# A change to a kernel

A Trainium2 kernel in raw Bass. Each change is traced through the code before it is run; then its result is given, and at the end why.

## The inputs

From the reference program:

~~~python
kernel_name = 'mk_gps_d1_gnn_r8_841c73'
~~~

The reference program's inputs, by name, type and shape:

~~~text
x: float32 [6250, 256]
src: int32 [100000]
dst: int32 [100000]
L0_gnn_W_s: float32 [256, 256]
L0_gnn_W_t: float32 [256, 256]
L0_gnn_W_attn: float32 [1, 256]
L0_gnn_W_fc: float32 [256, 256]
L0_gnn_b_fc: float32 [256]
L0_mix_w_qkv: float32 [1536, 256]
L0_mix_w_out: float32 [256, 512]
L0_mix_b_out: float32 [256]
L0_ffn_gate_w: float32 [256, 8]
L0_ffn_gate_b: float32 [8]
L0_ffn_w1: float32 [8, 256, 1024]
L0_ffn_b1: float32 [8, 1024]
L0_ffn_w2: float32 [8, 1024, 256]
L0_ffn_b2: float32 [8, 256]
~~~

## The kernel

This version passes the check below. Parts that the changes do not touch are left out, as marked.

~~~python
import concourse.bass as bass
from concourse import mybir
from contextlib import ExitStack
F32 = mybir.dt.float32
I32 = mybir.dt.int32
U8 = mybir.dt.uint8
ALU = mybir.AluOpType
ACT = mybir.ActivationFunctionType
AX = mybir.AxisListType
P = 128
FLOAT_MAX = 3.4028234663852886e38
BIG = 1.0e30
# ... lines 13 to 17 left out
        self.eng, self.sem, self.base, self.n = eng, sem, 0, 0
    def enter(self, i, first, per_pass):
        self.start, self.per_pass = self.base + self.n, per_pass
        self.base, self.n = self.start + (i - first) * per_pass, 0
    def leave(self, passes):
        assert self.n == self.per_pass, (self.n, self.per_pass)
        self.base, self.n = self.start + passes * self.per_pass, 0
    def done(self, ins):
        self.n += 1
        return ins.then_inc(self.sem, 1)
    def wait(self, but=0):
        self.eng.wait_ge(self.sem, self.base + self.n - but)
    def hold(self, past):
        hold(self.eng, self.sem, self.base + self.n, past)
    def then(self, ins):
        self.done(ins)
        self.wait()
# ... lines 35 to 40 left out
        steps.done(v.scalar_tensor_tensor(out=scratch, in0=scratch, scalar=-0.5, in1=value, op0=ALU.mult, op1=ALU.mult))
    else:
        steps.done(v.scalar_tensor_tensor(out=out, in0=scratch, scalar=1.5, in1=out, op0=ALU.add, op1=ALU.mult))
# ... lines 44 to 47 left out
RSQRT_STEPS = 10
def wait(eng, sem, value):
    if not isinstance(value, int) or value > 0:
        eng.wait_ge(sem, value)
def hold(eng, sem, value, held):
    if not isinstance(value, int) or value > 0:
        eng.wait_ge(sem, value)
        eng.sem_inc(held, 1)
# ... lines 56 to 59 left out
def span(t, n):
    return slice(t, t + n) if isinstance(t, int) else bass.ds(t, n)
def graph_transformer_kernel(nc, x, src, dst, W_s, W_t, W_attn, W_fc, b_fc, w_qkv, w_out, b_out,
                             gate_w, gate_b, w1, b1, w2, b2, out):
    N, D = x.shape
    E = src.shape[0]
    NT = (N + P - 1) // P
    NP = NT * P
    TAIL = N - (NT - 1) * P
    PAD_NODE = N if TAIL < P else NP - 1
    HALF = 8
    PASS = 2 * HALF
    PASSES = (E + P * PASS - 1) // (P * PASS)
    ET = PASSES * PASS
    HALVES = 2 * PASSES
    EC = ET + PASS
    FULL_B = E // (P * P)
    FULL_T = E // P - FULL_B * P
    REST = E % P
    ZW = D + 2
    HEADS, DH = 8, 64
    INNER = HEADS * DH
    PAIRS = INNER // P
    NE, _, F = w1.shape
    FT = F // P
# ... lines 85 to 93 left out
    RING = 4
    GROUPS_W = 4
    GROUP_ROWS = P // GROUPS_W
    GROUP_EDGES = HALF * P // GROUPS_W
    ACCS = 4
    POOL = 13756
    ACC_ROWS = NP + P
    SHIFT = NP - N
    HSTEP = P // 2
    assert DC == 2 and NT == PASSES and 0 < SHIFT < 32
# ... lines 104 to 110 stand in the diff
    with ExitStack() as ctx:
        def sb(name, shape, dt=F32):
# ... lines 113 to 115 left out
        s_held = sem("held")
        psum = ctx.enter_context(nc.psum_tensor("psum", [P, 8, 512], F32))
        x_all = sb("x_all", [P, NT, D])
        xn_all = sb("xn_all", [P, DC, SHIFT + NP])
        edges = sb("edges", [P, 2, EC], I32)
        attr = sb("attr", [P, 3, EC])
        dst_f = sb("dst_f", [P, EC])
        score_all = sb("score_all", [P, EC])
        ident = sb("ident", [P, P])
# ... lines 125 to 128 left out
        count = sb("count", [P, P])
# ... lines 130 to 133 left out
        group_id = sb("group_id", [P, HALVES + 4])
        group_base = sb("group_base", [1, GROUPS_W * HALVES], I32)
# ... lines 136 to 145 left out
        tab_sum = sb("tab_sum", [P, NT])
        max_rsum = sb("max_rsum", [P, NT, 2])
        neg_max = sb("neg_max", [P, 2])
# ... lines 149 to 179 left out
        pair = m.take(4, 2)
# ... lines 181 to 187 left out
        headmean = m.take(DC, 2 * HEADS)
        hi_i = m.take(EC).bitcast(I32)
        raw_e = m.take(2, FULL_B + 1, P).bitcast(I32)
        raw_f = m.take(2, FULL_B + 1, P)
# ... lines 192 to 197 stand in the diff
        spans = m.take(GROUPS_W + 2)
        start = m.take(1)
        misfit = m.take(1)
        diagonal = kv_raw[:, 4:8, :].rearrange("p o c -> p (o c)")[:, 0:GROUPS_W * HALVES].rearrange("p (g k) -> p g k", k=HALVES)
# ... lines 202 to 204 left out
        s_fill, s_x, s_edges, s_w = sem("fills_done"), sem("x_loaded"), sem("edges_loaded"), sem("weights_loaded")
# ... lines 206 to 210 left out
        s_rf, s_et, s_ec = sem("raw_edges_float"), sem("edges_transposed"), sem("edges_copied")
# ... lines 212 to 228 left out
        with nc.Block() as block:
            @block.sync
            def _(sp):
                sp.wait_ge(s_fill, 2)
                for j, e in enumerate((src, dst)):
                    sp.dma_start(raw_e[:, j, 0:FULL_B, :], e[0:FULL_B * P * P].rearrange("(b p c) -> p b c", p=P, c=P)).then_inc(s_edges, 16)
                    sp.dma_start(raw_e[0:FULL_T, j, FULL_B, :], e[FULL_B * P * P:FULL_B * P * P + FULL_T * P].rearrange("(p c) -> p c", c=P)).then_inc(s_edges, 16)
                    sp.dma_start(raw_e[FULL_T:FULL_T + 1, j, FULL_B, 0:REST], e[E - REST:E].rearrange("(p c) -> p c", p=1)).then_inc(s_edges, 16)
# ... lines 237 to 245 left out
                sp.dma_start(gw[:, :, :], gate_w.rearrange("(c p) e -> p c e", p=P)).then_inc(s_w, 16)
                sp.dma_start(gb[:, :], gate_b.partition_broadcast(P)).then_inc(s_w, 16)
# ... lines 248 to 255 stand in the diff
                    for j in range(HALF // GROUPS_W):
                        sp.dma_start(by_place[j, :, :, :], lo_f[j:n:HALF // GROUPS_W, b, :]).then_inc(s_edges, 16)
                sp.wait_ge(s_fill, 4)
                sp.wait_ge(s_dve, 4)
                sp.dma_start(proj_t[NP:NP + P, :], zeros[:, 0:ZW]).then_inc(s_zt, 16)
# ... lines 261 to 291 left out
            def _(v):
                v.memset(x_all[96:P, NT - 1, :], 0.0).then_inc(s_fill, 1)
                v.memset(raw_e, PAD_NODE).then_inc(s_fill, 1)
                v.memset(xn_all[:, :, 0:SHIFT], 0.0)
                v.memset(proj[:, :, 1, D:ZW], 0.0).then_inc(s_fill, 1)
# ... lines 297 to 300 left out
                v.memset(zeros[:, 510:511].bitcast(I32), N).then_inc(s_fill, 1)
                dve.done(v.memset(score_all[:, :], 0.0))
                dve.done(v.memset(tab_max[:, :], -BIG))
                dve.done(v.memset(tab_sum[:, :], 0.0))
# ... lines 305 to 311 stand in the diff
                        dve.done(v.bn_stats(stats[:, k, :], at(x_all, t + k)))
                    dve.hold(s_held)
                    for k in range(n):
                        dve.done(v.bn_aggr(pair[:, k, :], stats[:, k, :]))
# ... lines 316 to 401 left out
                for q in range(GROUPS_W):
                    v.tensor_scalar(diagonal[0:HALVES, q, :], ident[0:HALVES, 0:HALVES], extremes[0:HALVES, 0, q:q + 1], None, ALU.mult).then_inc(s_ends, 1)
# ... lines 404 to 406 left out
                dve.done(v.memset(group_id[:, HALVES:], 0.0))
                dve.done(v.tensor_copy(group_base.rearrange("p (k g) -> p g k", g=GROUPS_W), bases[0:1, 0:GROUPS_W, :]))
# ... lines 409 to 414 stand in the diff
                for c in range(DC):
                    w = wkvT[:, c, :].rearrange("p (h d) -> p h d", d=DH)
                    dve.then(v.tensor_reduce(headmean[:, c, :], w, AX.X, ALU.add))
# ... lines 418 to 483 left out
            def _(act):
# ... lines 485 to 491 left out
                def take(t, slot):
                    wait(act, s_tp, t + 1)
                    wait(act, s_pj, t - 1)
                    act.copy(xn_cols(t), psum[:, 6 + slot, 0:D].rearrange("p (c j) -> p c j", j=P))
                    act.copy(xnT[:, slot, :], psum[:, 6 + slot, 0:D]).then_inc(s_xt, 1)
# ... lines 497 to 501 left out
                def size(t, slot):
                    wait(act, s_lin, 3 * t + 3)
                    for j in range(2):
                        act.activation(abs_out[:, 2 * slot + j, :], lin_out[:, 2 * slot + j, :], ACT.Abs,
                                       accum_out=bounds[:, span(t, 1), j:j + 1].rearrange("p a c -> p (a c)")).then_inc(s_bd, 1)
# ... lines 507 to 542 left out
        part = m.take(NT)
        s_idx, s_zin1, s_zin = sem("indices_ready"), [sem(f"proj_s_in{i}") for i in range(HALF // 2)], [sem(f"z_in{i}") for i in range(PASS)]
        s_lk, s_sc, s_row, s_top = sem("leaky_done"), sem("score_done"), sem("rows_broadcast"), sem("top_done")
        s_dif, s_exp, s_hot = sem("top_difference"), sem("exp_done"), sem("hot_ready")
# ... lines 547 to 566 stand in the diff
        x_mix = m.take(D)
        squares_w = m.take(2, INNER)
        k_mix = m.take(INNER)
        v_mix = m.take(INNER)
        head_sq = m.take(2, HEADS)
        head_var = m.take(2, HEADS)
        norm_w = m.take(HEADS)
        inv_w = m.take(HEADS)
        scratch_w = m.take(HEADS)
# ... lines 576 to 586 stand in the diff
        s_xt3, s_kv, s_sq, s_kc, s_nv, s_dots = sem("mix_x_ready"), sem("kv_ready"), sem("squares_done"), sem("keys_copied"), sem("values_ready"), sem("dots_added")
# ... lines 588 to 615 stand in the diff
                        hold(g, s_idx, k + 1, s_held)
                        LAG = HALF // 2
                        def first(u):
                            g.indirect_dma_start(z[:, HALF * h + u, :], None, node_tab, bass.IndirectOffsetOnAxis(
                                ap=idx[h][:, 0, u:u + 1], axis=0)).then_inc(s_zin1[u % LAG], 16)
                        def second(u):
                            hold(g, s_zin1[u % LAG], 16 * (2 * k + u // LAG + 1), s_held)
                            g.indirect_dma_start(z[:, HALF * h + u, :], None, proj_t, bass.IndirectOffsetOnAxis(
                                ap=idx[h][:, 1, u:u + 1], axis=0), compute_op=ALU.add).then_inc(s_zin[HALF * h + u], 16)
# ... lines 625 to 631 left out
                    with g.Fori(0, PASSES) as i:
                        half(i, 0)
                        half(i, 1)
# ... lines 635 to 674 stand in the diff
                        wait(act, s_zin[HALF * h + u], 16 * (i + 1))
                        wait(act, s_sc, T - 3)
                        act.activation(lk[:, u % 4, :], z[:, HALF * h + u, :], ACT.Relu, scale=1.0 - SLOPE).then_inc(s_lk, 1)
                    def copy_tables(i, h, b):
# ... lines 679 to 681 left out
                        act.copy(tabs[:, 2 * b:2 * b + 2, :], psum[:, 4 + b, 0:2 * TABW].rearrange("p (t c) -> p t c", c=TABW)).then_inc(s_ev, 1)
                    def merge_exps(k):
                        wait(act, s_df2, k + 1)
                        act.activation(tabs[:, :, 0:NT], tabs[:, :, 0:NT], ACT.Exp).then_inc(s_ex2, 1)
                        act.activation(scale_old, scale_old, ACT.Exp).then_inc(s_ex2, 1)
                    def half(i, h):
# ... lines 688 to 696 left out
                        act.activation(expo, expo, ACT.Exp).then_inc(s_exp, 1)
# ... lines 698 to 702 left out
                    for b in range(4):
                        copy_tables(PASSES, 0, b)
                    merge_exps(2 * PASSES)
            @block.tensor
# ... lines 707 to 736 stand in the diff
                        mm.then_inc(s_tab, 1)
                    def keys_or_values(i, j):
                        wait(pe, s_xt3, i + 1)
                        wait(pe, (s_kc, s_nv)[j], i)
                        for c in range(DC):
                            mm = pe.matmul(psum[:, 4 + j, :], x_mix[:, c * P:(c + 1) * P],
                                           wkvT[:, c, j * INNER:(j + 1) * INNER], start=(c == 0), stop=(c == DC - 1))
                        mm.then_inc(s_kv, 1)
                    def add_dots(i):
                        wait(pe, s_kc, i + 1)
                        wait(pe, s_nv, i + 1)
                        for q in range(PAIRS):
# ... lines 749 to 782 stand in the diff
                        pe.matmul(psum[:, 4 + b, 0:2 * TABW], zeros[:, 0:P], zeros[:, 0:2 * TABW], start=True, stop=True).then_inc(s_tab, 1)
                    def half(i, h):
                        k = 2 * i + h
                        for u in range(HALF):
                            T = HALF * k + u
                            wait(pe, s_sc, T + 1)
# ... lines 789 to 809 left out
            @block.vector
# ... lines 811 to 851 stand in the diff
                            wait(v, s_sq, 2 * HEADS * (i + 1))
                            v.tensor_scalar(head_var, head_sq, 1.0 / DH, LN_EPS, ALU.mult, ALU.add).then_inc(s_red, 1)
                        elif n == 1:
# ... lines 855 to 859 left out
                    def mix_values(i):
                        dve.wait()
# ... lines 862 to 901 stand in the diff
                                                    scalar=-float(HSTEP), in1=by_half, op0=ALU.mult, op1=ALU.add))
# ... lines 903 to 935 stand in the diff
                        c = span(PASS * i + HALF * h, HALF)
                        dve.done(v.tensor_copy(at3[h], attr[:, :, c]))
                        v.tensor_copy(idx[h], edges[:, :, c]).then_inc(s_idx, 1)
                    def merge(k):
# ... lines 940 to 960 left out
                    def half(i, h):
# ... lines 962 to 969 left out
                        lo = at3[h][:, 2, :].unsqueeze(2).to_broadcast([P, HALF, P])
                        hi = at3[h][:, 1, :].unsqueeze(2).to_broadcast([P, HALF, NT])
# ... lines 972 to 985 left out
                        hot = hi_hot[h][:, :, NT:2 * NT]
# ... lines 987 to 1011 left out
            def _(sp):
                def clear(rows):
# ... lines 1014 to 1045 stand in the diff
                with sp.Else():
                    for a in range(ACCS):
# ... lines 1048 to 1080 left out
        LAST_STEP = HALVES + 24
# ... lines 1082 to 1137 left out
        s_idx, s_mr = sem("row_indices_ready"), sem("max_rsum_stored")
# ... lines 1139 to 1371 left out
                def add_dots(i):
                    wait(pe, s_kc, i + 1)
                    wait(pe, s_nv, i + 1)
                    for q in range(PAIRS):
                        mm = pe.matmul(psum[:, 6, q * P:(q + 1) * P], v_sb[:, q * P:(q + 1) * P], k_sb[:, q * P:(q + 1) * P],
                                       start=False, stop=True, skip_group_check=True)
                    mm.then_inc(s_dots, 1)
# ... lines 1379 to 1463 left out
                    def spread(i, h):
                        k = 2 * i + h
                        wait(pe, s_idx, k + 1)
                        wait(pe, s_pick, HALF * k)
                        for u in range(HALF):
                            mm = pe.matmul(psum[:, u // 4, (u % 4) * P:(u % 4 + 1) * P], dst_h[h][:, u:u + 1].to_broadcast([P, P]), ident[:, :],
                                           start=True, stop=True)
                        mm.then_inc(s_dr, 1)
# ... lines 1472 to 1479 left out
                    def whole(i):
                        spread(i, 0)
                        sums(i, 0)
                        keys_values(i)
                        spread(i, 1)
                        sums(i, 1)
                        add_dots(i)
# ... lines 1487 to 1499 left out
                def mix_norms(n, dve):
                    dve.wait()
                    if n == 0:
                        dve.done(v.tensor_tensor(norm_kv, var[:, 0, :], var[:, 1, :], ALU.mult))
                    else:
                        rsqrt_step(v, dve, n - 1, inv_kv, norm_kv, scratch)
                def mix_values(i, dve):
                    dve.wait()
                    wait(v, s_dots, i)
                    v.tensor_tensor(v_sb.rearrange("p (h d) -> p h d", d=DH), psum[:, 5, :].rearrange("p (h d) -> p h d", d=DH),
                                    inv_kv.unsqueeze(2).to_broadcast([P, HEADS, DH]), ALU.mult).then_inc(s_nv, 1)
                def mix(i, dve):
                    mix_squares(i, dve)
                    for n in range(RSQRT_STEPS + 1):
                        mix_norms(n, dve)
                    mix_values(i, dve)
# ... lines 1516 to 1737 left out
        pair = m.take(2, 2)
# ... lines 1739 to 1811 left out
                    def mix(t, slot):
                        wait(pe, s_x4, t + 1)
                        wait(pe, s_xa, t - 1)
                        for c in range(DC):
                            mm = pe.matmul(psum[:, slot, 0:D], x_tile[:, slot, c * P:(c + 1) * P], mixed[:, c, :], start=(c == 0), stop=(c == DC - 1))
                        mm.then_inc(s_mm, 1)
# ... lines 1818 to 1849 left out
                    def take(t, slot):
                        wait(act, s_mm, t - 1)
                        act.copy(x_tile[:, slot, :].rearrange("p (c j) -> p c j", j=P), xn_cols(t)).then_inc(s_x4, 1)
# ... lines 1853 to 1858 left out
                    def keep(t, slot):
                        wait(act, s_lg, t + 1)
                        act.copy(at(logits, t), psum[:, 6 + slot, 0:NE]).then_inc(s_lgc, 1)
# ... lines 1862 to 2064 left out
                def bring(e, s):
                    hold(g, s_tok, e + 1, s_held)
                    hold(g, s_out, CT * (e - 1), s_held)
                    for j in range(CT):
                        g.indirect_dma_start(x_back[:, CT * s + j, :], None, out, bass.IndirectOffsetOnAxis(ap=token_in[:, s, j:j + 1], axis=0),
                                             bounds_check=N - 1, oob_is_err=False).then_inc(s_xb[s], 16)
# ... lines 2071 to 2189 left out
~~~

## The check

Each version is built for the chip and then run in the instruction-level simulator with its race detector on. The run must end, and the outputs must be finite and agree with the reference within bounds. A version can fail by a data race, a semaphore race, a deadlock, NaN or inf, wrong values, a read of memory that it has not written, or a refusal by the build. The simulator fills memory that was never written with NaN and refuses most reads of bytes that still belong to an earlier tile.

## Change 1, to the kernel above

~~~diff
--- before.py
+++ after.py
@@ -104,7 +104,7 @@
     node_tab = nc.dram_tensor("node_tab", (NP, NODEW), F32, kind="Internal").ap()
     proj_t = nc.dram_tensor("proj_t", (NP + P, ZW), F32, kind="Internal").ap()
     kept_rows = nc.dram_tensor("kept_rows", (HALVES, P, KEEP, D), F32, kind="Internal").ap()
-    edge_rows = nc.dram_tensor("edge_rows", (1, ET * P), F32, kind="Internal").ap()
+    dst_rows = nc.dram_tensor("dst_rows", (1, ET * P), U8, kind="Internal").ap()
     lo_rows = nc.dram_tensor("lo_rows", (1, ET * P), U8, kind="Internal").ap()
     acc = [nc.dram_tensor(f"acc{a}", (ACC_ROWS, D), F32, kind="Internal").ap() for a in range(ACCS)]
     moe_in = nc.dram_tensor("moe_in", (NE * SLOTS + NP, ROWM), F32, kind="Internal").ap()
@@ -192,6 +192,8 @@
         abs_out = attr[:, :, :].rearrange("p j c -> p (j c)")[:, 1024:1024 + 4 * D].rearrange("p (a c) -> p a c", c=D)
         raw_lo = edges[:, :, :].rearrange("p j c -> p (j c)")[:, 0:(FULL_B + 1) * P].rearrange("p (b c) -> p b c", c=P)
         lo_f = attr[:, :, :].rearrange("p j c -> p (j c)")[:, 0:(FULL_B + 1) * P // 4].bitcast(U8).rearrange("p (b c) -> p b c", c=P)
+        dst_byte = attr[:, :, :].rearrange("p j c -> p (j c)")[:, (FULL_B + 1) * P // 4:(FULL_B + 1) * P // 2].bitcast(U8).rearrange("p (b c) -> p b c", c=P)
+        group_i = m.take(HALVES).bitcast(I32)
         dst_range = kv_raw[:, 0:4, :].rearrange("p o c -> p (o c)")[:, 0:2 * GROUPS_W * HALVES].rearrange("p (j g k) -> p j g k", j=2, k=HALVES)
         extremes = m.take(2, GROUPS_W)
         whole_range = m.take(2)
@@ -248,8 +250,8 @@
                 sp.dma_start(bias_row[:, 0, :], b_fc.rearrange("(a c) -> a c", a=1)).then_inc(s_w, 16)
                 sp.dma_start(bias_row[:, 1, :], b_out.rearrange("(a c) -> a c", a=1)).then_inc(s_w, 16)
                 sp.wait_ge(s_rf, 1)
-                sp.dma_start(edge_rows[0, 0:FULL_B * P * P].rearrange("(b p c) -> p b c", p=P, c=P), raw_f[:, 1, 0:FULL_B, :]).then_inc(s_edges, 16)
-                sp.dma_start(edge_rows[0, FULL_B * P * P:ET * P].rearrange("(p c) -> p c", c=P), raw_f[0:ET - FULL_B * P, 1, FULL_B, :]).then_inc(s_edges, 16)
+                sp.dma_start(dst_rows[0, 0:FULL_B * P * P].rearrange("(b p c) -> p b c", p=P, c=P), dst_byte[:, 0:FULL_B, :]).then_inc(s_edges, 16)
+                sp.dma_start(dst_rows[0, FULL_B * P * P:ET * P].rearrange("(p c) -> p c", c=P), dst_byte[0:ET - FULL_B * P, FULL_B, :]).then_inc(s_edges, 16)
                 for b in range(FULL_B + 1):
                     n = min(P, ET - b * P)
                     by_place = lo_rows[0, b * P * P:(b * P + n) * P].rearrange("(k j g c) -> j k g c", j=HALF // GROUPS_W, g=GROUPS_W, c=P)
@@ -305,7 +307,9 @@
                 v.wait_ge(s_edges, 96)
                 dve.done(v.tensor_copy(raw_f, raw_e))
                 dve.then(v.tensor_scalar(raw_lo, raw_e[:, 0, :, :], P - 1, None, ALU.bitwise_and))
-                v.tensor_copy(lo_f, raw_lo).then_inc(s_rf, 1)
+                dve.then(v.tensor_copy(lo_f, raw_lo))
+                dve.then(v.tensor_scalar(raw_lo, raw_e[:, 1, :, :], 2 * P - 1, None, ALU.bitwise_and))
+                v.tensor_copy(dst_byte, raw_lo).then_inc(s_rf, 1)
                 v.wait_ge(s_x, 32)
                 def measure(t, n):
                     for k in range(n):
@@ -409,6 +413,10 @@
                 for q in range(GROUPS_W):
                     rows_q = slice(q * GROUP_ROWS, (q + 1) * GROUP_ROWS)
                     dve.done(v.tensor_scalar(group_id[rows_q, 0:HALVES], bases[rows_q, q, :], row_in_group[rows_q, :], None, ALU.add))
+                dve.wait()
+                dve.then(v.tensor_copy(group_i, group_id[:, 0:HALVES]))
+                dve.then(v.tensor_scalar(group_i, group_i, 2 * P - 1, None, ALU.bitwise_and))
+                dve.done(v.tensor_copy(group_id[:, 0:HALVES], group_i))
                 dve.done(v.tensor_copy(attn_col[:, :], psum[:, 5, LAST + 1:LAST + 1 + DC]))
                 dve.done(v.tensor_scalar(fits[:, :], psum[:, 5, LAST:LAST + 1], 0.5, None, ALU.is_lt))
                 v.wait_ge(s_wc, GROUPS + 1)
@@ -547,20 +555,19 @@
         s_tab, s_ev, s_mrg, s_df2, s_ex2 = sem("tables_ready"), sem("tables_copied"), sem("merge_done"), sem("merge_differences"), sem("merge_exps")
         m = Arena()
         taken = [(m.take(KEEP, ZW + D), m.take(HALF - KEEP, ZW) if KEEP < HALF else None) for _ in range(RING - 1)]
-        w_idx = [m.take(HALF).bitcast(I32) for _ in range(RING)]
         attn_w = m.take(ZW)
+        zsum = m.take(4, ZW)
         m = Arena(x_all[:, :, :].rearrange("p t c -> p (t c)"), NT * D)
         taken.append((m.take(KEEP, ZW + D), m.take(HALF - KEEP, ZW) if KEEP < HALF else None))
         t_win = m.take(2, ZW)
         dot_w = m.take(4, ZW)
         turn_w = dot_w.rearrange("p a c -> p (a c)")[:, 0:NT * HALF].rearrange("p (m u) -> p m u", u=HALF)
-        dst_row = [m.take(GROUP_EDGES) for _ in range(2)]
+        dst_row = [m.take(GROUP_EDGES // 4).bitcast(U8) for _ in range(2)]
         hot_T = [m.take(GROUP_EDGES) for _ in range(2)]
         lo_w = [m.take(HALF, P) for _ in range(2)]
         hi_w = [m.take(HALF, NT) for _ in range(2)]
         vals = [m.take(HALF, NT) for _ in range(2)]
         scale_w = [m.take(1) for _ in range(2)]
-        score_w = [m.take(HALF) for _ in range(2)]
         expo_w = [m.take(HALF) for _ in range(2)]
         half_max = [m.take(1) for _ in range(2)]
         all_max = m.take(1)
@@ -576,11 +583,14 @@
         Z_BANK = (0, 1, 2, 3)
         TABLE = slice(P, P + NT)
         GATHERS = 4
+        BY_VECTOR = (1, 3)
+        BY_TENSOR = (0, 2)
         s_in = [[s_zin[(HALF // GATHERS) * r + g] for g in range(HALF // GATHERS)] for r in range(RING)]
         s_tw, s_dstr = s_zin1[0:2], s_zin1[2:4]
         s_hotT, s_z = sem("window_hot_ready"), sem("z_ready")
         s_vexp = sem("exp_values_ready")
         s_tread = s_mrg
+        s_zr, s_added = s_sc, s_idx
         s_hm, s_nm = sem("half_max_ready"), sem("running_max_ready")
         s_path2, s_last2 = sem("path_steps2"), sem("last_steps2")
         s_kst = s_zin[2 * RING:3 * RING]
@@ -588,28 +598,20 @@
         s_red = sem("squares_summed")
         def source_rows(r, u, n):
             return taken[r][0][:, u, 0:n] if u < KEEP else taken[r][1][:, u - KEEP, :]
-        FIRST_STEPS = 6
-        STEP_PASSES = (HALVES - 2 - FIRST_STEPS) // RING
-        LAST_STEP = FIRST_STEPS + RING * STEP_PASSES
         with nc.Block() as block:
             @block.gpsimd
             def _(g):
                 with g.If(windowed(g) > 0):
-                    def fetch(k, r):
-                        hold(g, s_idx, k + 1, s_held)
-                        hold(g, s_kst[r], 4 * (k - r), s_held)
+                    def fetch(k):
+                        r = k % RING
+                        wait(g, s_kst[r], 16 * (k // RING))
                         for u in range(HALF):
                             if u % GATHERS == 0:
-                                hold(g, s_z, HALF * (k - RING) + u + GATHERS, s_held)
+                                wait(g, s_zr, HALF * (k - RING) + u + GATHERS)
                             g.indirect_dma_start(source_rows(r, u, ZW + D), None, node_tab, bass.IndirectOffsetOnAxis(
-                                ap=w_idx[r][:, u:u + 1], axis=0)).then_inc(s_in[r][u // GATHERS], 16)
-                    for k in range(RING):
-                        fetch(k, k)
-                    with g.Fori(1, HALVES // RING) as i:
-                        for r in range(RING):
-                            fetch(RING * i + r, r)
-                    for k in range(HALVES // RING * RING, HALVES):
-                        fetch(k, k % RING)
+                                ap=edges[:, 0, HALF * k + u:HALF * k + u + 1], axis=0)).then_inc(s_in[r][u // GATHERS], 16)
+                    for k in range(HALVES):
+                        fetch(k)
                 with g.Else():
                     def half(i, h):
                         k = 2 * i + h
@@ -635,40 +637,37 @@
             @block.scalar
             def _(act):
                 with act.If(windowed(act) > 0):
-                    def step(k, h):
+                    def step(k):
+                        h = k % 2
                         wait(act, s_nm, k + 1)
                         wait(act, s_vexp, HALF * (k - 1))
-                        act.activation(expo_w[h], score_w[h], ACT.Exp, bias=neg_max[:, h:h + 1]).then_inc(s_exp, 1)
+                        act.activation(expo_w[h], score_all[:, HALF * k:HALF * (k + 1)], ACT.Exp, bias=neg_max[:, h:h + 1]).then_inc(s_exp, 1)
                         act.activation(scale_w[h], neg_max[:, 1 - h:2 - h], ACT.Exp, scale=-1.0, bias=neg_max[:, h:h + 1]).then_inc(s_ex2, 1)
-                        wait(act, s_hot, k + 1)
+                        wait(act, s_hot, 3 * k + 2)
                         wait(act, s_tab, k - 1)
-                        hold(act, s_exp, k + 1, s_held)
+                        wait(act, s_exp, k + 1)
                         for u in range(HALF):
                             act.activation(vals[h][:, u, :], hi_w[h][:, u, :], ACT.Copy, scale=expo_w[h][:, u:u + 1]).then_inc(s_vexp, 1)
                     def bring(i):
                         wait(act, s_kv, 2 * i)
                         act.copy(x_mix.rearrange("p (c j) -> p c j", j=P), xn_cols(i)).then_inc(s_xt3, 1)
-                    def read(i):
+                    def square(i, j):
                         wait(act, s_red, i)
-                        for j in range(2):
-                            wait(act, s_kv, 2 * i + j + 1)
-                            for q in range(HEADS):
-                                act.activation(squares_w[:, j, q * DH:(q + 1) * DH], psum[:, 4 + j, q * DH:(q + 1) * DH], ACT.Square,
-                                               accum_out=head_sq[:, j, q:q + 1]).then_inc(s_sq, 1)
-                            if j == 0:
-                                wait(act, s_dots, i)
-                                act.copy(k_mix, psum[:, 4, :]).then_inc(s_kc, 1)
-                    def whole(i, last=False):
-                        step(2 * i, 0)
-                        read(i)
-                        if not last:
-                            bring(i + 1)
-                        step(2 * i + 1, 1)
+                        wait(act, s_kv, 2 * i + j + 1)
+                        for q in range(HEADS):
+                            act.activation(squares_w[:, j, q * DH:(q + 1) * DH], psum[:, 4 + j, q * DH:(q + 1) * DH], ACT.Square,
+                                           accum_out=head_sq[:, j, q:q + 1]).then_inc(s_sq, 1)
+                    def copy_keys(i):
+                        wait(act, s_dots, i)
+                        act.copy(k_mix, psum[:, 4, :]).then_inc(s_kc, 1)
                     bring(0)
-                    whole(0)
-                    with act.Fori(1, PASSES - 1) as i:
-                        whole(i)
-                    whole(PASSES - 1, last=True)
+                    for k in range(HALVES):
+                        step(k)
+                        square(k // 2, k % 2)
+                        if k % 2 == 1:
+                            copy_keys(k // 2)
+                            if k // 2 + 1 < PASSES:
+                                bring(k // 2 + 1)
                 with act.Else():
                     def leaky(i, h, u):
                         T = PASS * i + HALF * h + u
@@ -707,30 +706,34 @@
             def _(pe):
                 with pe.If(windowed(pe) > 0):
                     pe.matmul(psum[:, 6, :], zeros[:, 0:P], zeros[:, :], start=True, stop=True)
-                    def sum_z(k, h, r, pair):
-                        first = 2 * pair
-                        j = first // GROUPS_W
+                    def expand(k, pair):
+                        h, j = k % 2, pair // 2
                         if pair == 0:
                             wait(pe, s_hotT, k + 1)
-                            wait(pe, s_tw[h], 32 * (k - h) + 64)
-                        for u in range(first, first + 2):
+                            wait(pe, s_tw[h], 64 * (k // 2 + 1))
+                        for u in (2 * pair, 2 * pair + 1):
                             q = u % GROUPS_W
                             rows_q = slice(q * GROUP_ROWS, (q + 1) * GROUP_ROWS)
-                            wait(pe, s_sc, HALF * k + u - 3)
-                            pe.matmul(psum[:, Z_BANK[q], 0:ZW], hot_T[h][rows_q, j * P:(j + 1) * P], t_win[rows_q, h, :], start=True, stop=False,
-                                      tile_position=(q * GROUP_ROWS, 0))
-                        for u in range(first, first + 2):
+                            wait(pe, s_zr, HALF * k + u - 3)
+                            mm = pe.matmul(psum[:, Z_BANK[q], 0:ZW], hot_T[h][rows_q, j * P:(j + 1) * P], t_win[rows_q, h, :], start=True,
+                                           stop=(pair in BY_VECTOR), tile_position=(q * GROUP_ROWS, 0))
+                            if pair in BY_VECTOR:
+                                mm.then_inc(s_z, 1)
+                    def add_rows(k, pair):
+                        r = k % RING
+                        for u in (2 * pair, 2 * pair + 1):
                             if u % GATHERS == 0:
-                                wait(pe, s_in[r][u // GATHERS], 4 * GATHERS * (k - r) + 16 * GATHERS)
+                                wait(pe, s_in[r][u // GATHERS], 16 * GATHERS * (k // RING + 1))
                             pe.matmul(psum[:, Z_BANK[u % GROUPS_W], 0:ZW], ident[:, :], source_rows(r, u, ZW), start=False, stop=True).then_inc(s_z, 1)
-                    def spread(k, h):
+                    def spread(k):
                         wait(pe, s_hm, k + 1)
                         wait(pe, s_tread, k - 1)
-                        pe.matmul(psum[:, 7, 0:P], half_max[h].to_broadcast([P, P]), ident[:, :], start=True, stop=True).then_inc(s_row, 1)
-                    def tables(k, h):
-                        wait(pe, s_hot, k + 1)
+                        pe.matmul(psum[:, 7, 0:P], half_max[k % 2].to_broadcast([P, P]), ident[:, :], start=True, stop=True).then_inc(s_row, 1)
+                    def tables(k):
+                        h = k % 2
+                        wait(pe, s_hot, 3 * k + 3)
                         wait(pe, s_vexp, HALF * k + HALF)
-                        wait(pe, s_nm, min(k + 2, HALVES) if isinstance(k, int) else k + 2)
+                        wait(pe, s_nm, min(k + 2, HALVES))
                         wait(pe, s_tread, k)
                         for u in range(HALF):
                             mm = pe.matmul(psum[:, 7, TABLE], lo_w[h][:, u, :], vals[h][:, u, :], start=(u == 0), stop=(u == HALF - 1))
@@ -749,34 +752,35 @@
                             mm = pe.matmul(psum[:, 6, q * P:(q + 1) * P], v_mix[:, q * P:(q + 1) * P], k_mix[:, q * P:(q + 1) * P],
                                            start=False, stop=True, skip_group_check=True)
                         mm.then_inc(s_dots, 1)
-                    def step(k, j, i):
-                        h = j % 2
-                        r = (j + 1) % RING
-                        sum_z(k + 1, 1 - h, r, 0)
-                        if h == 0 and j > 0:
-                            add_dots(i - 1)
-                        sum_z(k + 1, 1 - h, r, 1)
-                        if h == 0:
-                            keys_or_values(i, 0)
-                        spread(k, h)
-                        sum_z(k + 1, 1 - h, r, 2)
-                        if h == 0:
-                            keys_or_values(i, 1)
-                        sum_z(k + 1, 1 - h, r, 3)
-                        if j > 0:
-                            tables(k - 1, 1 - h)
-                    for pair in range(HALF // 2):
-                        sum_z(0, 0, 0, pair)
-                    for k in range(FIRST_STEPS):
-                        step(k, k, k // 2)
-                    with pe.Fori(0, STEP_PASSES) as i:
-                        for j in range(FIRST_STEPS, FIRST_STEPS + RING):
-                            step(RING * i + j, j, 2 * i + j // 2)
-                    for k in range(LAST_STEP, HALVES - 1):
-                        step(k, k, k // 2)
-                    spread(HALVES - 1, 1)
-                    tables(HALVES - 2, 0)
-                    tables(HALVES - 1, 1)
+                    def first_part(k):
+                        if k % 2 == 0:
+                            keys_or_values(k // 2, 0)
+                        elif k > 1:
+                            add_dots(k // 2 - 1)
+                        spread(k)
+                    def second_part(k):
+                        if k % 2 == 1:
+                            keys_or_values(k // 2, 1)
+                        if k > 0:
+                            tables(k - 1)
+                    expand(0, 0)
+                    add_rows(0, 0)
+                    expand(0, 1)
+                    expand(0, 2)
+                    add_rows(0, 2)
+                    for k in range(HALVES - 1):
+                        expand(k, 3)
+                        expand(k + 1, 0)
+                        add_rows(k + 1, 0)
+                        first_part(k)
+                        expand(k + 1, 1)
+                        expand(k + 1, 2)
+                        add_rows(k + 1, 2)
+                        second_part(k)
+                    expand(HALVES - 1, 3)
+                    first_part(HALVES - 1)
+                    second_part(HALVES - 1)
+                    tables(HALVES - 1)
                     add_dots(PASSES - 1)
                 with pe.Else():
                     for b in range(4):
@@ -811,41 +815,53 @@
             def _(v):
                 with v.If(windowed(v) > 0):
                     dve = Steps(v, s_path2)
-                    def indices(k, r):
-                        v.tensor_copy(w_idx[r], edges[:, 0, span(HALF * k, HALF)]).then_inc(s_idx, 1)
-                    def hot(k, h):
-                        wait(v, s_dstr[h], 8 * (k - h) + 16)
+                    def hot(k):
+                        h = k % 2
+                        wait(v, s_dstr[h], 16 * (k // 2 + 1))
                         wait(v, s_z, HALF * (k - 1))
-                        v.tensor_scalar(hot_T[h], dst_row[h], group_id[:, span(k, 1)], None, ALU.is_equal).then_inc(s_hotT, 1)
-                    def weighted_sum(k, h, u):
-                        hold(v, s_z, HALF * k + u + 1, s_held)
+                        v.tensor_scalar(hot_T[h], dst_row[h], group_id[:, k:k + 1], None, ALU.is_equal).then_inc(s_hotT, 1)
+                    def score_at(k, u):
+                        return score_all[:, HALF * k + u:HALF * k + u + 1]
+                    def weigh_sum(k, u):
+                        wait(v, s_z, HALF * k + u + 1)
                         v.scalar_tensor_tensor(out=dot_w[:, u % 4, :], in0=psum[:, Z_BANK[u % GROUPS_W], 0:ZW], scalar=0.0, in1=attn_w, op0=ALU.max,
-                                               op1=ALU.mult, accum_out=score_w[h][:, u:u + 1]).then_inc(s_sc, 1)
-                    def half_top(k, h):
-                        wait(v, s_sc, HALF * k + HALF)
-                        v.tensor_reduce(half_max[h], score_w[h], AX.X, ALU.max).then_inc(s_hm, 1)
-                        dve.done(v.tensor_copy(score_all[:, span(HALF * k, HALF)], score_w[h]))
-                    def running_max(k, h):
+                                               op1=ALU.mult, accum_out=score_at(k, u)).then_inc(s_zr, 1)
+                    def add_row(k, u):
+                        r = k % RING
+                        wait(v, s_z, HALF * k + u + 1)
+                        wait(v, s_in[r][u // GATHERS], 16 * GATHERS * (k // RING + 1))
+                        v.tensor_tensor(zsum[:, u // GROUPS_W * 2 + u % 2, :], psum[:, Z_BANK[u % GROUPS_W], 0:ZW], source_rows(r, u, ZW), ALU.add).then_inc(s_zr, 1)
+                    def weigh_row(k, u):
+                        wait(v, s_zr, HALF * k + u + 1)
+                        v.scalar_tensor_tensor(out=dot_w[:, u % 4, :], in0=zsum[:, u // GROUPS_W * 2 + u % 2, :], scalar=0.0, in1=attn_w, op0=ALU.max, op1=ALU.mult,
+                                               accum_out=score_at(k, u)).then_inc(s_added, 1)
+                    def half_top(k):
+                        wait(v, s_zr, HALF * k + HALF)
+                        wait(v, s_added, HALF // 2 * (k + 1))
+                        v.tensor_reduce(half_max[k % 2], score_all[:, HALF * k:HALF * (k + 1)], AX.X, ALU.max).then_inc(s_hm, 1)
+                    def running_max(k):
+                        h = k % 2
                         wait(v, s_row, k + 1)
                         wait(v, s_ex2, k)
                         dve.then(v.tensor_reduce(all_max, psum[:, 7, 0:P], AX.X, ALU.max))
                         v.tensor_scalar(neg_max[:, h:h + 1], all_max, -1.0, neg_max[:, 1 - h:2 - h], ALU.mult, ALU.min).then_inc(s_nm, 1)
-                    def lo_hots(k, h, part):
+                        wait(v, s_nm, k + 1)
+                    def lo_hots(k, part):
                         n = HALF // 2
                         if part == 0:
                             wait(v, s_tab, k - 1)
-                        lo = attr[:, 2, span(HALF * k + n * part, n)].unsqueeze(2).to_broadcast([P, n, P])
-                        dve.done(v.tensor_tensor(lo_w[h][:, n * part:n * (part + 1), :], lo, count[:, :].unsqueeze(1).to_broadcast([P, n, P]), ALU.is_equal))
-                    def hi_hots(k, h):
-                        hi = attr[:, 1, span(HALF * k, HALF)].unsqueeze(2).to_broadcast([P, HALF, NT])
+                        lo = attr[:, 2, HALF * k + n * part:HALF * k + n * (part + 1)].unsqueeze(2).to_broadcast([P, n, P])
+                        ins = v.tensor_tensor(lo_w[k % 2][:, n * part:n * (part + 1), :], lo, count[:, :].unsqueeze(1).to_broadcast([P, n, P]), ALU.is_equal)
+                        ins.then_inc(s_hot, 1)
+                    def hi_hots(k):
+                        hi = attr[:, 1, HALF * k:HALF * (k + 1)].unsqueeze(2).to_broadcast([P, HALF, NT])
                         wait(v, s_vexp, HALF * (k - 1))
-                        dve.wait()
-                        v.tensor_tensor(hi_w[h], hi, count[:, 0:NT].unsqueeze(1).to_broadcast([P, HALF, NT]), ALU.is_equal).then_inc(s_hot, 1)
-                    def merge(k, h):
+                        v.tensor_tensor(hi_w[k % 2], hi, count[:, 0:NT].unsqueeze(1).to_broadcast([P, HALF, NT]), ALU.is_equal).then_inc(s_hot, 1)
+                    def merge(k):
                         wait(v, s_tab, k + 1)
                         wait(v, s_ex2, k + 1)
                         wait(v, s_tread, k)
-                        v.scalar_tensor_tensor(out=tab_sum[:, :], in0=tab_sum[:, :], scalar=scale_w[h], in1=psum[:, 7, TABLE], op0=ALU.mult,
+                        v.scalar_tensor_tensor(out=tab_sum[:, :], in0=tab_sum[:, :], scalar=scale_w[k % 2], in1=psum[:, 7, TABLE], op0=ALU.mult,
                                                op1=ALU.add).then_inc(s_tread, 1)
                     def mix_norms(i, n):
                         if n == 0:
@@ -862,40 +878,12 @@
                         wait(v, s_dots, i)
                         v.tensor_tensor(v_mix.rearrange("p (h d) -> p h d", d=DH), psum[:, 5, :].rearrange("p (h d) -> p h d", d=DH),
                                         inv_w.unsqueeze(2).to_broadcast([P, HEADS, DH]), ALU.mult).then_inc(s_nv, 1)
-                    MIX_AT = ((0,), (1, 2), (3,), (4,), (5, 6), (7,), (8, 9), (10, 11))
-                    assert sum(len(n) for n in MIX_AT) == RSQRT_STEPS + 2
-                    def step(k, j, i):
-                        h = j % 2
-                        wait(v, s_ex2, k)
-                        for u in range(HALF):
-                            weighted_sum(k + 1, 1 - h, u)
-                            if u == 0:
-                                lo_hots(k, h, 0)
-                            if u == 1 and j > 1:
-                                merge(k - 2, h)
-                            if u == 2:
-                                lo_hots(k, h, 1)
-                            if u == 3:
-                                hi_hots(k, h)
-                            if u == 4:
-                                running_max(k, h)
-                            if u == 5 and (not isinstance(k, int) or k + 2 < HALVES):
-                                hot(k + 2, h)
-                            if h == 1:
-                                for n in MIX_AT[u]:
-                                    mix_norms(i, n)
-                        half_top(k + 1, 1 - h)
-                        if not isinstance(k, int) or k + 1 + RING < HALVES:
-                            indices(k + 1 + RING, (j + 1) % RING)
-                        if h == 1:
-                            mix_values(i)
-                        wait(v, s_nm, k + 1)
-                        dve.wait()
-                    PER_PAIR = 2 * 4 + RSQRT_STEPS + 1
+                    def mix(k, a, b):
+                        if k % 2 == 0 and k > 0:
+                            for n in range(a, b):
+                                mix_norms(k // 2 - 1, n)
                     dve.done(v.memset(neg_max[:, 1:2], BIG))
                     dve.then(v.tensor_scalar(attn_w, attn[:, :], 1.0 - SLOPE, None, ALU.mult))
-                    for k in range(RING):
-                        indices(k, k)
                     by_half = dst_f[:, 0:ET].rearrange("p (k u) -> p k u", u=HALF)
                     odd = dst_f[:, 0:ET].rearrange("p (m a u) -> p m a u", a=2, u=HALF)[:, :, 1, :]
                     dve.then(v.scalar_tensor_tensor(out=by_half, in0=count[:, 0:HALVES].unsqueeze(2).to_broadcast([P, HALVES, HALF]),
@@ -903,33 +891,62 @@
                     dve.then(v.tensor_scalar(dst_f[:, 0:ET], dst_f[:, 0:ET], float(SHIFT), None, ALU.add))
                     dve.then(v.tensor_scalar(turn_w, odd, float(HSTEP), -float(P), ALU.is_ge, ALU.mult))
                     dve.then(v.scalar_tensor_tensor(out=odd, in0=odd, scalar=float(HSTEP), in1=turn_w, op0=ALU.add, op1=ALU.add))
-                    hot(0, 0)
-                    hot(1, 1)
-                    for u in range(HALF):
-                        weighted_sum(0, 0, u)
-                    half_top(0, 0)
-                    indices(RING, 0)
-                    dve.wait()
-                    for k in range(FIRST_STEPS):
-                        step(k, k, k // 2)
-                    with v.Fori(0, STEP_PASSES) as i:
-                        dve.enter(i, 0, 2 * PER_PAIR)
-                        for j in range(FIRST_STEPS, FIRST_STEPS + RING):
-                            step(RING * i + j, j, 2 * i + j // 2)
-                    dve.leave(STEP_PASSES)
-                    for k in range(LAST_STEP, HALVES - 1):
-                        step(k, k, k // 2)
-                    merge(HALVES - 3, 1)
-                    lo_hots(HALVES - 1, 1, 0)
-                    lo_hots(HALVES - 1, 1, 1)
-                    hi_hots(HALVES - 1, 1)
-                    running_max(HALVES - 1, 1)
+                    hot(0)
+                    hot(1)
+                    weigh_sum(0, 0)
+                    weigh_sum(0, 1)
+                    add_row(0, 2)
+                    add_row(0, 3)
+                    weigh_sum(0, 4)
+                    weigh_sum(0, 5)
+                    weigh_row(0, 2)
+                    weigh_row(0, 3)
+                    for k in range(HALVES):
+                        more = k + 1 < HALVES
+                        add_row(k, 6)
+                        add_row(k, 7)
+                        mix(k, 0, 2)
+                        weigh_row(k, 6)
+                        weigh_row(k, 7)
+                        mix(k, 2, 3)
+                        half_top(k)
+                        if more:
+                            weigh_sum(k + 1, 0)
+                            weigh_sum(k + 1, 1)
+                        mix(k, 3, 5)
+                        lo_hots(k, 0)
+                        mix(k, 5, 6)
+                        if more:
+                            add_row(k + 1, 2)
+                            add_row(k + 1, 3)
+                        mix(k, 6, 7)
+                        running_max(k)
+                        hi_hots(k)
+                        mix(k, 7, 8)
+                        if more:
+                            weigh_sum(k + 1, 4)
+                            weigh_sum(k + 1, 5)
+                        mix(k, 8, 9)
+                        lo_hots(k, 1)
+                        mix(k, 9, 10)
+                        if more:
+                            weigh_row(k + 1, 2)
+                            mix(k, 10, 11)
+                            weigh_row(k + 1, 3)
+                            mix(k, 11, 12)
+                        if k + 2 < HALVES:
+                            hot(k + 2)
+                        if k > 1:
+                            merge(k - 2)
+                        if k % 2 == 0 and k > 0:
+                            mix_values(k // 2 - 1)
                     for n in range(RSQRT_STEPS + 2):
                         mix_norms(PASSES - 1, n)
                     mix_values(PASSES - 1)
-                    merge(HALVES - 2, 0)
-                    merge(HALVES - 1, 1)
+                    merge(HALVES - 2)
+                    merge(HALVES - 1)
                     wait(v, s_tread, HALVES)
+                    dve.wait()
                 with v.Else():
                     dve = Steps(v, s_path2)
                     def prepare(i, h):
@@ -1014,32 +1031,27 @@
                     sp.dma_start(rows.rearrange("(t p) c -> p t c", p=P),
                                  zeros[:, 0:D].unsqueeze(1).to_broadcast([P, rows.shape[0] // P, D])).then_inc(s_zero, 16)
                 with sp.If(windowed(sp) > 0):
-                    def fetch(k, h):
-                        hold(sp, s_hotT, k - 1, s_held)
+                    def fetch(k):
+                        h = k % 2
+                        wait(sp, s_hotT, k - 1)
                         sp.dma_start(dst_row[h],
-                                     edge_rows[0, span(k * HALF * P, HALF * P)].rearrange("(g c) -> g c", c=GROUP_EDGES).unsqueeze(1)
+                                     dst_rows[0, k * HALF * P:(k + 1) * HALF * P].rearrange("(g c) -> g c", c=GROUP_EDGES).unsqueeze(1)
                                      .to_broadcast([GROUPS_W, GROUP_ROWS, GROUP_EDGES])).then_inc(s_dstr[h], 16)
-                        hold(sp, s_z, HALF * (k - 1), s_held)
+                        wait(sp, s_z, HALF * (k - 1))
                         for q in range(GROUPS_W):
-                            base = sp.value_load(group_base[0:1, span(GROUPS_W * k + q, 1)], min_val=0, max_val=NP)
+                            base = sp.value_load(group_base[0:1, GROUPS_W * k + q:GROUPS_W * k + q + 1], min_val=0, max_val=NP)
                             sp.dma_start(t_win[q * GROUP_ROWS:(q + 1) * GROUP_ROWS, h, :], proj_t[bass.ds(base, GROUP_ROWS), :]).then_inc(s_tw[h], 16)
-                    def keep(k, r):
+                    def keep(k):
+                        r = k % RING
                         for g in range((KEEP + GATHERS - 1) // GATHERS):
-                            hold(sp, s_in[r][g], 4 * GATHERS * (k - r) + 16 * GATHERS, s_held)
-                        sp.dma_start(kept_rows[span(k, 1), :, :, :].rearrange("k p u c -> p (k u) c"), taken[r][0][:, :, ZW:ZW + D]).then_inc(s_kst[r], 16)
-                    def next_half(k, r):
-                        keep(k, r)
-                        fetch(k + 2, r % 2)
-                    fetch(0, 0)
-                    fetch(1, 1)
-                    LOOPS = HALVES // RING - 1
-                    with sp.Fori(0, LOOPS) as i:
-                        for r in range(RING):
-                            next_half(RING * i + r, r)
-                    for k in range(LOOPS * RING, HALVES - 2):
-                        next_half(k, k % RING)
-                    for k in range(HALVES - 2, HALVES):
-                        keep(k, k % RING)
+                            wait(sp, s_in[r][g], 16 * GATHERS * (k // RING + 1))
+                        sp.dma_start(kept_rows[k, :, :, :], taken[r][0][:, :, ZW:ZW + D]).then_inc(s_kst[r], 16)
+                    fetch(0)
+                    fetch(1)
+                    for k in range(HALVES):
+                        keep(k)
+                        if k + 2 < HALVES:
+                            fetch(k + 2)
                     sp.wait_ge(s_zero, 16)
                     for r in range(RING):
                         sp.wait_ge(s_kst[r], 16 * len(range(r, HALVES, RING)))
~~~

### Trace

1. The hunks, in order.
 - `edge_rows` (F32 DRAM) becomes `dst_rows` (U8). New views: `dst_byte` over `attr`, and `group_i` from the arena.
 - sync: two stores now read `dst_byte`, still incrementing `s_edges`.
 - vector: `raw_lo` is reused for `dst & 255`, then `dst_byte` is written with `s_rf`. `group_id` is masked through `group_i`.
 - Buffers: `w_idx` and `score_w` go, `zsum` is added, `dst_row` becomes U8. `s_zr` is `s_sc`, `s_added` is `s_idx`, and `s_tread` stays `s_mrg`.
 - gpsimd: `fetch(k)` is unrolled and uses `edges` as its index.
 - scalar: `step`, `square`, `copy_keys` are unrolled.
 - tensor: `sum_z` splits into `expand` and `add_rows`; the loop order is new.
 - vector: `weigh_sum`, `add_row`, `weigh_row` replace `weighted_sum`; `merge` moves.
 - sync: `fetch`/`keep` are unrolled.

2. Byte path. Is `raw_lo` overwritten while still being read? `dve.then(v.tensor_copy(lo_f, raw_lo))` waits before the new `tensor_scalar`, and that also ends in `then` before the `dst_byte` copy. `s_rf` comes last, behind every wait, so both byte arrays are complete when sync passes `sp.wait_ge(s_rf, 1)`. `lo_f` ends at word (FULL_B+1)*32 and `dst_byte` starts there: disjoint. Values 0 to 255 fit U8.

3. `group_id`. `dve.wait()` precedes the copy to `group_i`, each later step is a `then`, and the last is a `done`. The operations are an F32-to-I32 copy, a bitwise AND on I32, and a copy back. Both sides of the equality are then modulo 256. Where the true ids span less than 256 within a group, equality is unchanged; the `fits` computation is in omitted lines. In the branch, `hot(0)` follows several `dve.then` calls, which cover the last `done`.

4. Counts on `s_z`. PE issues `add_rows(0,0)` to 2, `expand(0,1)` to 4 (pair 1 is in `BY_VECTOR`), `add_rows(0,2)` to 6, `expand(0,3)` to 8, `add_rows(1,0)` to 10. Slot u of half k is therefore number 8k+u+1, which `wait(v, s_z, HALF * k + u + 1)` expects. The Trainium skill's TensorE page says matmuls complete in program order.

5. Counts on `s_zr`. Vector increments in slot order: `weigh_sum` 0 and 1, `add_row` 2 and 3, `weigh_sum` 4 and 5, `add_row` 6 and 7. The wait `HALF * k + u - 3` in `expand` is met by the reader of slot u-4, the previous user of bank u%4. For k=1, u=0 that is 5, from slot 4 of half 0. Bank reuse is ordered.

6. `zsum`. Slots 2,3,6,7 use indices 0,1,2,3. `add_row(1,2)` rewrites index 0 after `weigh_row(0,2)`. Is that reuse ordered? `half_top(0)` waits `s_added` 4, which covers it. `add_row(k,6)` is likewise behind `half_top(k-1)`.

7. `s_hot`. Vector order is `lo_hots(k,0)`, `hi_hots(k)`, `lo_hots(k,1)`, giving 3k+1, 3k+2, 3k+3. Scalar waits 3k+2 and `tables` waits 3k+3: both match.

8. Sync and gpsimd. `fetch(2)` waits `s_hotT` 1 and `s_z` 8, covering `hot(0)` and all half-0 uses of `t_win[0]`. gpsimd `fetch(4)` waits `s_kst[0]` 16 and `s_zr` 4 then 8. Slots 2,3,6,7 count when `add_row` has read their rows, so the ring slot is free.

9. Vector and tensor streams together, k=0. PE: `expand(0,3)` needs `s_zr` 3 and 4, `expand(1,0)` needs 5 and 6, all from the vector prologue. `spread(0)` needs `s_hm` 1, and `wait(pe, s_tread, k - 1)` is -1, so no wait. Vector passes `half_top(0)`, `weigh_sum(1,0)`, `add_row(1,2)` after `expand(1,1)`, `running_max(0)`, `weigh_sum(1,4)` and `hot(2)`. Nothing sticks.

10. k=1. `spread(1)` waits `s_tread` 0, again no wait. PE then does `expand(2,1)`, `expand(2,2)`, `add_rows(2,2)`, `keys_or_values(0,1)`, and `tables(0)`, whose `s_nm` need is 2, met by `running_max(1)`. Vector reaches `hot(3)`; with k=1 the line `if k > 1:` skips `merge`. `s_tread` is still 0.

11. k=2. PE: `expand(2,3)` (`s_zr` 19, 20), `expand(3,0)` (21, 22), `add_rows(3,0)` bring `s_z` to 26. `keys_or_values(1,0)` needs `s_xt3` 2 and `s_kc` 1, both given by scalar after half 1. Then `spread(2)` needs `s_hm` 3 and `wait(pe, s_tread, 1)`. Who gives `s_tread` its first increment? Only `merge(0)`, which ends `.then_inc(s_tread, 1)`.

12. Where is `merge(0)` on the vector queue? In `for k in range(HALVES)` it is `if k > 1: merge(k - 2)`, after `hot(k + 2)` near the end of iteration 2. Before it stand `add_row(3, 2)`, which waits `s_z` 28-1 = 27, and `running_max(2)`, which waits `s_row` 3. `s_z` 27 is incremented by `expand(3, 1)`, queued on PE after `first_part(2)` and hence after `spread(2)`. `s_row` 3 is incremented by `spread(2)` itself.

13. Could something else raise `s_tread`? `merge(k)` itself waits `s_tread` k, and the end waits exactly `HALVES` with one merge per half. The other `s_mrg` user belongs to the Else branch. In the removed code `merge(k - 2, h)` stood at `u == 1`, after slots 0 and 1 only, whose matmuls preceded `spread(k)`; the new position loses that. The omitted `mix_norms` lines belong to the unchanged norm chain and nothing printed links them to this semaphore.

14. The cycle: PE at `spread(2)` waits for `merge(0)`; vector at `add_row(3,2)` waits for `expand(3,1)`, behind `spread(2)`. Neither depends on timing. The remaining engines then drain and stop.

15. Weighing. Byte copies, bank reuse, `zsum` and the counters close. The cycle is certain on every schedule once the windowed branch runs, which is the branch this rewrite serves; the `fits` flag is data dependent and its computation is not printed. The forecast is a hang at half 2.

Verdict before the run: it deadlocks (chance of passing: 6 in 100).

### Result

The version deadlocked.

~~~text
DeadlockException: Deadlock detected!
simulate(): machine quiescent with 33 timeline(s) still parked — deadlock:
  Core 0: PE waits for DVE, DVE waits for PE.
  The program has branches, so an instruction said to be still to come may never run.
  Core 0: PE is stuck at I-6716 (Matmult, kernel.py:731): merge_done (Sem158) is 0 and must be >= 1. DVE I-11560 (TensorScalarPtr, kernel.py:864) would add 1, but comes 23 instructions after I-11521, where DVE is stuck; 102 more instructions would add to it.
  Core 0: DVE is stuck at I-11521 (EventSemaphore, just before kernel.py:833): z_ready (Sem162) is 26 and must be >= 27. PE I-6718 (Matmult, kernel.py:718) would add 1, but comes 1 instruction after I-6716, where PE is stuck; 757 
~~~

## Trying a fix

Steps 11 to 14 found it. `merge_done` at 0 is `s_tread`, awaited by `spread(2)` at I-6716; `z_ready` at 26 is `s_z`, awaited by `add_row(3, 2)`. `merge(k - 2)` must therefore precede `add_row(k + 1, 2)`. The message is cut after 757.

~~~diff
--- before.py
+++ after.py
@@ -914,4 +914,6 @@
                             weigh_sum(k + 1, 0)
                             weigh_sum(k + 1, 1)
+                        if k > 1:
+                            merge(k - 2)
                         mix(k, 3, 5)
                         lo_hots(k, 0)
@@ -937,6 +939,4 @@
                         if k + 2 < HALVES:
                             hot(k + 2)
-                        if k > 1:
-                            merge(k - 2)
                         if k % 2 == 0 and k > 0:
                             mix_values(k // 2 - 1)
~~~

`merge(k - 2)` needs `tables(k - 2)`, which PE issues before `spread(k)`, so both sides advance. It now also reads `scale_w` before `running_max(k)` lets scalar rewrite it, and the last two merges stay after the loop. Counts and space are unchanged. What remains is a second fault hidden by the early stop, in the byte comparison, the same-engine reuse of `dot_w` or the left-out lines; the other waits close when walked for a general half. Chance of passing: 85 in 100.

The patched version passed the check.

The run confirms that the moved call removes the cycle under the check; the patched version was not run on a chip. The patch cures the fault and keeps the whole rewrite. The moved call adds little waiting: `lo_hots(k, 0)`, which follows it after `mix(k, 3, 5)`, waits for the same `s_tab` count, `running_max(k - 1)` has already waited for `s_ex2` k-1, and `s_tread` k-2 comes from the earlier merges on the same queue. The closings for bytes and `dot_w` were not tested alone.

## Why change 1 failed

The rule comes from the code and the message: a wait cannot be met by an increment queued behind an instruction that depends on that wait. Before the change `merge` stood at `u == 1` and `running_max` at `u == 4`, which also kept the read of `scale_w` ahead of its rewriting by `step(k)`. A chip would hang too, since the Trainium skill's hang page names an unsatisfiable set of semaphore waits as a usual cause. No chip run is shown.

The trace in hindsight. The verdict was right, for the right cause. Steps 11, 12 and 14 decided it, step 12 by placing `merge(0)` behind `add_row(3, 2)`; they hold.

Step 13 rested on left-out lines for `mix_norms`; the message confirms that the increment to come is the one in `merge`. The deadlock also settles step 15's doubt whether the windowed branch runs.

The trace noted that the late `merge(k - 2)` also stood behind `running_max(k)`, but not that `running_max(k)` lets the scalar engine rewrite the `scale_w` that `merge` still has to read. The patched version restores that order too. Its pass fits the closings on bytes, bank reuse, `zsum` and counters as far as the check sees.

To carry over. When a loop over two in-order queues is reordered, place each cross-engine increment against its waiter and check that nothing ahead of the increment needs work queued behind that waiter. Trace up to the first trip where guards such as `k > 1` and waits such as `k - 1` become active, here half 2.
